# A change to a kernel

A Trainium2 kernel in raw Bass. Each change is traced through the code before it is run; then its result is given, and at the end why.

## The inputs

From the reference program:

~~~python
kernel_name = 'mk_early_fusion_d2_tok_img768_r4_3024fa'
~~~

The reference program's inputs, by name, type and shape:

~~~text
x: float32 [16, 3, 128, 128]
txt: float32 [16, 32, 192]
L0_tok_ln_weight: float32 [3840]
L0_tok_ln_bias: float32 [3840]
L0_tok_proj_weight: float32 [192, 3840]
L0_tok_proj_bias: float32 [192]
L0_attn_W_reduce: float32 [192, 96]
L0_attn_b_reduce: float32 [96]
L0_attn_W_qkv: float32 [96, 288]
L0_attn_b_qkv: float32 [288]
L0_attn_W_proj: float32 [96, 192]
L0_attn_b_proj: float32 [192]
L0_ffn_w_router: float32 [192, 8]
L0_ffn_wi: float32 [8, 192, 768]
L0_ffn_wo: float32 [8, 768, 192]
L1_attn_w_qkv: float32 [576, 192]
L1_attn_w_proj: float32 [192, 192]
L1_attn_b_proj: float32 [192]
L1_ffn_slot_params: float32 [192, 8, 4]
L1_ffn_scale: float32 []
L1_ffn_W_down: float32 [8, 192, 24]
L1_ffn_b_down: float32 [8, 24]
L1_ffn_W_up: float32 [8, 24, 192]
L1_ffn_b_up: float32 [8, 192]
~~~

## The kernel

This version passes the check below. Parts that the changes do not touch are left out, as marked.

~~~python
from contextlib import ExitStack
import concourse.bass as bass
from concourse import mybir
ALU = mybir.AluOpType
ACT = mybir.ActivationFunctionType
F32 = mybir.dt.float32
AX_X = mybir.AxisListType.X
B, C, IMG, PATCH = 16, 3, 128, 16
SIDE = IMG // PATCH
IMG_TOK = SIDE * SIDE
TXT_TOK = 32
N = IMG_TOK + TXT_TOK
D = 192
HD = D // 2
PAIRS = B // 2
# ... lines 16 to 28 left out
E, F = 8, 768
S = 2 * N
CAP = int(2 * 1.25 * S / E)
# ... lines 32 to 34 left out
NS, PS_, HS = 8, 4, 24
NP = NS * PS_
LN_EPS = 1e-5
L1_EPS = 1e-12
L2_EPS = 1e-6
TINY = 1e-18
# ... lines 41 to 47 left out
def build(nc, xin, xhalo, txt, wtok, wtok2, lnw, lnb, tokbias, consts, wred, bred, wqkv0, bqkv0, wproj0, bproj0,
          wrouter, wi, wo, wq1, wkv1, wproj1, bproj1, slots, lscale, wdown, bdown, wup, bup, out):
    with ExitStack() as ctx:
        def sb(name, shape, dt=F32):
            return ctx.enter_context(nc.sbuf_tensor("sb_" + name, shape, dt))
        sems = {}
        def sem(name):
            if name not in sems:
                sems[name] = ctx.enter_context(nc.semaphore(name))
            return sems[name]
        PS = ctx.enter_context(nc.psum_tensor("banks", [128, 8, 512], F32))
# ... lines 59 to 64 left out
        shared = sb("w_tok_e_out", [128, PAIRS * E // 2, D])
# ... lines 66 to 69 left out
        shared2 = sb("tok_xeT", [128, 2 * E * PAIRS * CAP])
        nx = 2 * KT * 128
        x_k = shared2[:, 0:nx].rearrange("k (q t n) -> k q t n", q=2, t=KT)
        x_sq = shared2[:, nx:2 * nx].rearrange("k (q t n) -> k q t n", q=2, t=KT)
        w_eff = shared2[:, 2 * nx:2 * nx + KT * (D + 1)].rearrange("k (t n) -> k t n", t=KT)
# ... lines 75 to 87 left out
        mv = sb("mv", [N, 4, 2])
        rs_tmp = sb("rs_tmp", [128, 8, 4])
        rs = sb("rs", [128, 4])
# ... lines 91 to 117 left out
        xeT = shared2[0:HD].rearrange("k (a e g c) -> k a e g c", a=2, e=E, g=PAIRS)
# ... lines 119 to 121 left out
        e_out = shared[:].rearrange("s (g e) d -> s g e d", g=PAIRS)
# ... lines 123 to 132 left out
        den = sb("den", [HD, 2, 6, 4])
        slot_raw = sb("slot_raw", [HD, 2, NP])
        slot_sq = sb("slot_sq", [HD, 2, NP])
        slot_n = sb("slot_n", [HD, 2, NP])
        slot_s = sb("slot_s", [HD, 6, 2 * PS_])
        l_scale = sb("l_scale", [HD, 1])
        w_down = sb("w_down", [HD, 2, D])
# ... lines 140 to 147 stand in the diff
        dspT = sb("dspT", [128, N])
        d_st = sb("d_st", [128, 3])
        dsp = sb("dsp", [N, 4 * NP])
        x_tT = shared3[:, 0:2 * B * NP].rearrange("k (a s) -> k a s", a=2)
        hidS = shared4[0:HD, 4608:4608 + 2 * B * NP].rearrange("k (a s) -> k a s", a=2)
        y_t = shared2[:, 0:4 * D].rearrange("s (j d) -> s j d", j=4)
        ident = const("ident")
# ... lines 155 to 157 left out
        def flip(dst, src):
            rows = src.shape[0]
            return nc.tensor.transpose(dst, src, ident[0:rows, 0:rows])
        block = ctx.enter_context(nc.Block())
        @block.sync
        def _(sp):
# ... lines 164 to 175 left out
            with sp.Fori(1, PAIRS // 2) as i:
                for q in range(2):
                    sp.wait_ge(sem("tok_ps"), i * 2 + (q - 1))
                    sp.dma_start(x_k[:, q, 0:KT - 1], xin[bass.ds(i * 2 + q, 1)]).then_inc(sem(f"x_in{q}"), 16)
                    sp.dma_start(x_k[0:HALO2, q, KT - 1], xhalo[bass.ds(i * 2 + q, 1)]).then_inc(sem(f"x_in{q}"), 16)
# ... lines 181 to 185 left out
            for dst, src in [(w_q1[:], wq1), (w_kv1[:], wkv1), (w_proj1[:], wproj1),
                             (b_proj1[:], bproj1.partition_broadcast(N)), (slot_raw[:], slots),
                             (l_scale[:], lscale.partition_broadcast(HD)), (w_down[:], wdown), (b_down[:], bdown),
                             (w_up[:], wup), (b_up[:], bup)]:
                sp.dma_start(dst, src).then_inc(sem("layer1_in"), 16)
            with sp.Fori(0, E // 2) as i:
                for q in range(2):
                    sp.wait_ge(sem("eo_ps"), i * 4 + 2 * q + 2)
                    sp.dma_start(wi_sl[:, q], wi[bass.ds(i * 2 + q, 1)]).then_inc(sem(f"wexp_in{q}"), 16)
                    sp.dma_start(wo_sl[:, q], wo[bass.ds(i * 2 + q, 1)]).then_inc(sem(f"wexp_in{q}"), 16)
# ... lines 196 to 201 left out
        def _(gp):
# ... lines 203 to 209 left out
            gp.tensor_copy(w_eff[:, :, D], const("mult")).then_inc(sem("mult_ready"), 1)
            gp.wait_ge(sem("attn0_in"), 16 * 7)
            def keep_normalized(i):
                gp.wait_ge(sem("r_xn"), i * 4 + 4)
                gp.tensor_copy(xn2_all[:, bass.ds(i * 4, 4), :], xnr[:]).then_inc(sem("r_kept"), 1)
            with gp.Fori(0, B // 4) as i:
                gp.wait_ge(sem("a_xn"), i * 4 + 4)
                for p in range(4):
                    hp = h_all[:, bass.ds(i * 4 + (4 + p), 1), :]
                    gp.tensor_tensor(hp, hp, b_proj0[:].unsqueeze(1), ALU.add).then_inc(sem("h_biased"), 1)
                keep_normalized(i)
            keep_normalized(B // 4)
            with gp.Fori(0, PAIRS // 2) as i:
                for q in range(2):
# ... lines 224 to 226 left out
                    gp.tensor_copy(x_disp[:, q], xn2[:, bass.ds(i * 4 + 2 * q, 2), :]).then_inc(sem("xdisp"), 1)
            gp.wait_ge(sem("layer1_in"), 16 * 10)
            gp.wait_ge(sem("xeT"), 2 * PAIRS + 4)
            gp.memset(shared3[:], 0.0).then_inc(sem("pads_zero"), 1)
            with gp.Fori(0, B // 4) as i:
                gp.wait_ge(sem("b_xn"), i * 4 + 4)
                for p in range(4):
                    hp = h[:, bass.ds(i * 4 + p, 1), :]
                    gp.tensor_tensor(hp, hp, b_proj1[:].unsqueeze(1), ALU.add).then_inc(sem("h_biased"), 1)
        @block.tensor
        def _(pe):
            pe.sem_inc(sem("disp_ps"), 4)
            pe.sem_inc(sem("eo_ps"), 4)
            pe.sem_inc(sem("b_h"), 2)
# ... lines 241 to 266 left out
                        mm = nc.tensor.matmul(PS[:, 2 + q, 200:201], x_sq[0:rows, q, t], const("mult")[0:rows, t:t + 1],
                                              start=(t == 0), stop=(t == KT - 1))
# ... lines 269 to 382 left out
            pe.wait_ge(sem("xeT"), 2 * PAIRS + 4)
# ... lines 384 to 406 left out
            pe.wait_ge(sem("layer1_in"), 16 * 10)
            def turn_comb(i):
                for q in range(2):
                    for p in range(2):
                        pe.wait_ge(sem("comb"), i * 4 + 2 * q + p + 1)
                        for ep in range(E // 2):
                            mm = flip(PS[:, 4 * q + p, ep * N:(ep + 1) * N],
                                      comb[:, q, p, 2 * ep:2 * ep + 2].rearrange("t e c -> t (e c)"))
                        mm.then_inc(sem("combT_ps"), 1)
            def combine(i):
                for q in range(2):
                    for p in range(2):
                        pe.wait_ge(sem("combT"), i * 4 + 2 * q + p + 1)
                        for ep in range(E // 2):
                            mm = nc.tensor.matmul(PS[0:N, 4 * q + 2, p * D:(p + 1) * D], combT[:, q, p, ep],
                                                  e_out[:, bass.ds(i * 2 + q, 1), ep].rearrange("s g d -> s (g d)"),
                                                  start=(ep == 0), stop=(ep == E // 2 - 1))
                    mm.then_inc(sem("moe_ps"), 1)
            def linear_inputs(i):
                for q in range(2):
                    pe.wait_ge(sem("b_xn"), i * 4 + 2 * q + 2)
                    for p in range(2):
                        for kh in range(2):
                            mm = flip(PS[0:HD, 4 * q + 3, (kh * 2 + p) * N:(kh * 2 + p + 1) * N],
                                      xn[:, 2 * q + p, kh * HD:(kh + 1) * HD])
                    mm.then_inc(sem("b_xnT_ps"), 1)
                for q in range(2):
                    pe.wait_ge(sem("b_xnT"), i * 2 + q + 1)
                    pe.wait_ge(sem("b_h"), i * 2 + q + 1)
                    for p in range(2):
                        for kh in range(2):
                            mm = nc.tensor.matmul(PS[0:N, 4 * q + p, 0:2 * D], xnT[:, q, kh, p * N:(p + 1) * N],
                                                  w_kv1[:, kh], start=(kh == 0), stop=(kh == 1))
                        mm.then_inc(sem("b_kv_ps"), 1)
                    for mh in range(2):
                        for kh in range(2):
                            mm = nc.tensor.matmul(PS[0:HD, 4 * q + 2, mh * 2 * N:(mh + 1) * 2 * N],
                                                  w_q1[:, kh, mh * HD:(mh + 1) * HD], xnT[:, q, kh],
                                                  start=(kh == 0), stop=(kh == 1))
# ... lines 446 to 477 left out
            LAST = B // 4 - 1
            turn_comb(0)
            combine(0)
            with pe.Fori(0, LAST) as i:
                linear_inputs(i)
                pe.wait_ge(sem("b_kv"), i * 4 + 4)
                pe.wait_ge(sem("b_absk"), i * 4 + 4)
                turn_comb(i + 1)
                keys_values(i)
                pe.wait_ge(sem("b_q1T"), i * 2 + 2)
                combine(i + 1)
                linear_outputs(i)
            linear_inputs(LAST)
# ... lines 491 to 524 stand in the diff
                    mm = nc.tensor.matmul(PS[0:HD, mh], w_down[:, kh, mh * HD:(mh + 1) * HD], x_tT[:, kh],
                                          start=(kh == 0), stop=(kh == 1))
                mm.then_inc(sem("s_hid_ps"), 1)
            pe.wait_ge(sem("s_hidm"), 2)
            for j in range(4):
                if j >= 2:
                    pe.wait_ge(sem("s_yt"), j - 1)
                for mh in range(2):
# ... lines 533 to 535 left out
            for b in range(B):
# ... lines 537 to 540 left out
                rows = slice(p * NP, (p + 1) * NP)
                nc.tensor.matmul(PS[0:N, 4 + b % 4, 0:D], cmbT[rows, j], y_t[rows, j], start=True,
                                 stop=True).then_inc(sem("s_y_ps"), 1)
        @block.scalar
        def _(act):
            def rsqrt_seed(var, tmp, dst, eps, done):
                nc.scalar.activation(tmp, var, ACT.Ln, bias=eps).then_inc(sem("act_ln"), 1)
                act.wait_ge(sem("act_ln"), done)
                return nc.scalar.activation(dst, tmp, ACT.Exp, scale=-0.5)
            act.sem_inc(sem("xeT"), 4)
            act.sem_inc(sem("hidT"), 2)
            eps = eps_col[:, 0:1]
            act.preload_act_table_set("natural_log_exp_and_others")
            act.wait_ge(sem("eps_ready"), 2)
            with act.Fori(0, PAIRS // 2) as i:
                for q in range(2):
# ... lines 557 to 560 left out
                    rsqrt_seed(tok_stat[:, 3:4], tok_stat[:, 4:5], tok_stat[:, 5:6], eps,
                               i * 2 + q + 1).then_inc(sem("tok_seed"), 1)
            LN0 = PAIRS
            act.wait_ge(sem("attn0_in"), 16 * 7)
            act.wait_ge(sem("pads_zero"), 4)
            def norm_seed(i):
                act.wait_ge(sem("a_mv"), i * 4 + 4)
                rsqrt_seed(mv[:, :, 1], rs_tmp[0:N, 0], rs_tmp[0:N, 1], eps[0:N],
                           i * 2 + LN0 + 1).then_inc(sem("a_seed"), 1)
            def route_seed(i):
                act.wait_ge(sem("r_mv"), i * 4 + 4)
                rsqrt_seed(mv[:, :, 1], rs_tmp[0:N, 0], rs_tmp[0:N, 1], eps[0:N],
                           i * 2 + LN0 + 2).then_inc(sem("r_seed"), 1)
            def route_drain(i):
                for q in range(2):
                    act.wait_ge(sem("r_xnT_ps"), i * 2 + q + 1)
                    nc.scalar.copy(xnT[:, q].rearrange("k a t -> k (a t)"), PS[0:HD, 4 * q + 3, 0:4 * N]
                                   ).then_inc(sem("r_xnT"), 1)
                for q in range(2):
                    act.wait_ge(sem("r_logit_ps"), i * 2 + q + 1)
                    nc.scalar.copy(logits_all[:, bass.ds(i * 4 + 2 * q, 2), :],
# ... lines 582 to 584 left out
            with act.Fori(0, B // 4) as i:
                for q in range(2):
                    act.wait_ge(sem("a_xnT_ps"), i * 2 + q + 1)
                    nc.scalar.copy(xnT[:, q].rearrange("k a t -> k (a t)"), PS[0:HD, 4 * q, 0:4 * N]).then_inc(sem("a_xnT"), 1)
                route_seed(i)
                for q in range(2):
                    act.wait_ge(sem("a_xr_ps"), i * 2 + q + 1)
                    nc.scalar.activation(xrT[:, q], PS[0:C1, 4 * q + 1, 0:2 * N], ACT.Identity, bias=b_red[:]
                                         ).then_inc(sem("a_xrT"), 1)
                    nc.scalar.activation(xr_rep[:, q], PS[0:C1, 4 * q + 1, 0:2 * N].rearrange("c (a t) -> c a t", t=SEG)
                                         .unsqueeze(2).to_broadcast([C1, 2 * SEGS, GRP, SEG]), ACT.Identity, bias=b_red[:]
                                         ).then_inc(sem("a_xrT"), 1)
                for q in range(2):
                    act.wait_ge(sem("a_kexp"), i * 2 + q + 1)
                    nc.scalar.activation(qT[:, q, :, :, 0:SEG],
                                         PS[0:C1, 4 * q, 0:2 * N].rearrange("c (p s t) -> c p s t", p=2, s=SEGS),
                                         ACT.Identity, bias=b_qkv0[:, 0:1]).then_inc(sem("a_qT"), 1)
                for q in range(2):
                    act.wait_ge(sem("a_sub"), i * 2 + q + 1)
                    nc.scalar.activation(prob[:, q], prob[:, q], ACT.Exp, scale=SCALE0).then_inc(sem("a_exp"), 1)
                route_drain(i)
                norm_seed(i + 1)
                for q in range(2):
                    for p in range(2):
                        act.wait_ge(sem("a_probT_ps"), i * 4 + 2 * q + p + 1)
                        nc.scalar.copy(probT[:, q, p].rearrange("k g t -> k (g t)"),
                                       PS[0:GRP * SEG, 4 * q + (0 if p else 3), 0:NGRP * 128]).then_inc(sem("a_probT"), 1)
                for q in range(2):
                    act.wait_ge(sem("a_oT_ps"), i * 2 + q + 1)
                    nc.scalar.activation(oT[:, q], PS[0:C1, 4 * q + 1, 0:2 * N], ACT.Identity, bias=b_qkv0[:, 2:3]
# ... lines 615 to 621 stand in the diff
                for q in range(2):
                    for dh in range(2):
                        act.wait_ge(sem("disp_ps"), i * 4 + 2 * q + dh + 5)
# ... lines 625 to 630 stand in the diff
                        act.wait_ge(sem("hid_ps"), i * 2 * FT + q * FT + f + 1)
                        if f == 0:
                            act.wait_ge(sem("eo_ps"), i * 4 + 2 * q + 2)
                        nc.scalar.activation(hidT[:, q, f], PS[:, f % 2, 0:SLOTS], ACT.Relu).then_inc(sem("hidT"), 1)
            def drain_comb(i):
                for q in range(2):
                    for p in range(2):
                        act.wait_ge(sem("combT_ps"), i * 4 + 2 * q + p + 1)
                        nc.scalar.copy(combT[:, q, p].rearrange("s e t -> s (e t)"), PS[:, 4 * q + p, 0:E // 2 * N]
                                       ).then_inc(sem("combT"), 1)
            def linear_seed(i):
                act.wait_ge(sem("b_mv"), i * 4 + 4)
                rsqrt_seed(mv[:, :, 1], rs_tmp[0:N, 0], rs_tmp[0:N, 1], eps[0:N], i + LN1 + 1).then_inc(sem("b_seed"), 1)
            def drain_inputs(i):
                for q in range(2):
# ... lines 646 to 651 stand in the diff
                        nc.scalar.activation(abs_k[:, q, p], PS[0:N, 4 * q + p, 0:D], ACT.Abs).then_inc(sem("b_absk"), 1)
                    act.wait_ge(sem("b_q_ps"), i * 2 + q + 1)
                    nc.scalar.copy(q1T[:, q].rearrange("k a t -> k (a t)"), PS[0:HD, 4 * q + 2, 0:4 * N]).then_inc(sem("b_q1T"), 1)
            def drain_outputs(i):
                for q in range(2):
# ... lines 657 to 696 stand in the diff
        @block.vector
        def _(ve):
            def refine(var, eps, seed, t, dst, base, per, i, k):
                def tick(ins, j):
                    ins.then_inc(sem("dve_newton"), 1)
                    ve.wait_ge(sem("dve_newton"), i * (4 * per) + (base + 4 * k + j))
                tick(ve.scalar_tensor_tensor(t[0], var, eps, seed, ALU.add, ALU.mult), 1)
                tick(ve.tensor_tensor(t[1], t[0], seed, ALU.mult), 2)
                tick(ve.tensor_scalar(t[2], t[1], -0.5, 1.5, ALU.mult, ALU.add), 3)
                tick(ve.tensor_tensor(dst, t[2], seed, ALU.mult), 4)
            ve.sem_inc(sem("e_out"), 4)
            ve.memset(eps_col[:, 0:1], LN_EPS).then_inc(sem("eps_ready"), 1)
# ... lines 709 to 712 left out
            for t in range(KT - 1):
                shifts = range(5 * t, 5 * t + 5) if t < KT_IN else range(5 * t, 5 * t + 1)
                for k in shifts:
# ... lines 716 to 718 left out
                    if k == shifts[0]:
                        ins = ve.tensor_scalar(dst, w_tok[:, k], ln_w[:, k:k + 1], None, ALU.mult)
                    else:
                        ve.wait_ge(sem("fold"), n)
                        ins = ve.scalar_tensor_tensor(dst, w_tok[:, k], ln_w[:, k:k + 1], dst, ALU.mult, ALU.add)
                    if k == shifts[-1]:
                        ins.then_inc(sem("w_eff"), 1)
                    else:
                        ins.then_inc(sem("fold"), 1)
                        n += 1
            ve.wait_ge(sem("wtok2_in"), 16)
            ve.tensor_scalar(w_eff[0:HALO2, KT - 1, 0:D], w_tok2[:], ln_w[0:HALO2, W_TILES:W_TILES + 1], None,
                             ALU.mult).then_inc(sem("w_eff"), 1)
            ve.wait_ge(sem("bias_row_ps"), 1)
            ve.wait_ge(sem("tokbias_in"), 16)
            ve.tensor_tensor(bias_row[:], PS[:, 0, 0:D], tok_bias[:], ALU.add).then_inc(sem("bias_row"), 1)
# ... lines 735 to 739 left out
            with ve.Fori(0, PAIRS // 2) as i:
                for q in range(2):
                    ps = PS[:, 2 + q]
                    ve.wait_ge(sem("tok_ps"), i * 2 + q + 1)
                    ve.tensor_scalar(st[:, 0:1], ps[:, D:D + 1], -1.0 / PATCH_DIM, None, ALU.mult).then_inc(sem("tok_m"), 1)
                    ve.tensor_scalar(st[:, 1:2], ps[:, 200:201], 1.0 / PATCH_DIM, None, ALU.mult).then_inc(sem("tok_m"), 1)
                    ve.wait_ge(sem("tok_m"), i * 6 + q * 3 + 2)
                    ve.tensor_tensor(st[:, 2:3], st[:, 0:1], st[:, 0:1], ALU.mult).then_inc(sem("tok_m"), 1)
                    ve.wait_ge(sem("tok_m"), i * 6 + q * 3 + 3)
                    ve.tensor_tensor(st[:, 3:4], st[:, 1:2], st[:, 2:3], ALU.subtract).then_inc(sem("tok_var"), 1)
                    ve.scalar_tensor_tensor(tok_mid[:], col_sum[:], st[:, 0:1], ps[:, 0:D], ALU.mult, ALU.add
                                            ).then_inc(sem("tok_mid"), 1)
                    ve.wait_ge(sem("tok_seed"), i * 2 + q + 1)
                    refine(st[:, 3:4], LN_EPS, st[:, 5:6], [st[:, 6:7], st[:, 7:8], st[:, 8:9]], st[:, 9:10], 0, 2, i, q)
                    ve.wait_ge(sem("tok_mid"), i * 2 + q + 3)
                    for p in range(2):
                        rows = slice(p * IMG_TOK, (p + 1) * IMG_TOK)
                        ve.scalar_tensor_tensor(h[0:IMG_TOK, bass.ds(i * 4 + 2 * q + p, 1), :].rearrange("t b d -> t (b d)"),
                                                tok_mid[rows], st[rows, 9:10], bias_row[rows], ALU.mult, ALU.add
                                                ).then_inc(sem("h_tok"), 1)
            NW0 = 4 * PAIRS
            def moments(i, np_, name, base, per, at=4):
                stand(ve)
                for p in range(np_):
                    ve.bn_stats(stat6[:, p], h_all[:, bass.ds(i * np_ + (at + p), 1), :].rearrange("t b d -> t (b d)")
                                ).then_inc(sem("stat6"), 1)
                for p in range(np_):
                    ve.wait_ge(sem("stat6"), i * per + (base + p + 1))
                    stand(ve)
                    ve.bn_aggr(mv[:, p], stat6[:, p]).then_inc(sem(name + "_mv"), 1)
            def normalize(i, np_, name, dst, scale, at=4):
                for p in range(np_):
                    ve.tensor_scalar(dst[:, p], h_all[:, bass.ds(i * np_ + (at + p), 1), :].rearrange("t b d -> t (b d)"),
                                     mv[:, p, 0:1], scale[0:N, p:p + 1], ALU.subtract, ALU.mult).then_inc(sem(name), 1)
            tmp4 = [rs_tmp[0:N, 2], rs_tmp[0:N, 3], rs_tmp[0:N, 4]]
# ... lines 775 to 777 left out
            hm = const("headmask", C1).unsqueeze(2).to_broadcast([C1, GRP, 2 * N])
            vm = const("vmask", GRP * SEG)
            every_key = [128, NGRP, 2 * GRP, SEG]
            def norm_rest(i):
                ve.wait_ge(sem("a_seed"), i + 1)
                refine(mv[:, :, 1], LN_EPS, rs_tmp[0:N, 1], tmp4, rs[0:N], NW0, 2, i, 0)
                normalize(i, 4, "a_xn", xn, rs)
            def route_norm(i):
                moments(i, 4, "r", 4, 8, at=0)
                ve.wait_ge(sem("r_seed"), i + 1)
                refine(mv[:, :, 1], LN_EPS, rs_tmp[0:N, 1], tmp4, rs[0:N], NW0, 2, i, 1)
                normalize(i, 4, "r_xn", xnr, rs, at=0)
            ve.wait_ge(sem("pads_zero"), 4)
            moments(0, 4, "a", 0, 8)
            norm_rest(0)
            with ve.Fori(0, B // 4) as i:
                route_norm(i)
                for q in range(2):
                    ve.wait_ge(sem("a_qk_ps"), i * 2 + q + 1)
                    ve.scalar_tensor_tensor(k_exp[:, q], PS[0:C1, 4 * q, 2 * N:4 * N].unsqueeze(1).to_broadcast([C1, GRP, 2 * N]),
                                            b_qkv0[:, 1:2], hm, ALU.add, ALU.mult).then_inc(sem("a_kexp"), 1)
                for q in range(2):
                    for p in range(2):
                        ve.wait_ge(sem("a_v_ps"), i * 4 + 2 * q + p + 1)
                        ve.tensor_tensor(v_exp[:, q, p].rearrange("k s (g c) -> k (s g) c", g=NGRP),
                                         PS[0:GRP * SEG, 4 * q + 2 + p, 0:SEGS * C1].rearrange("k (a c) -> k a c", c=32),
                                         vm.unsqueeze(1).to_broadcast([GRP * SEG, SEGS * NGRP, 32]), ALU.mult
                                         ).then_inc(sem("a_vexp"), 1)
                for q in range(2):
# ... lines 807 to 809 left out
                    ve.tensor_reduce(smax[:, q], s_ps, AX_X, ALU.max).then_inc(sem("a_max"), 1)
                    ve.wait_ge(sem("a_max"), i * 2 + q + 1)
                    ve.tensor_tensor(pr, s_ps, smax[:, q].unsqueeze(3).to_broadcast(every_key), ALU.subtract
                                     ).then_inc(sem("a_sub"), 1)
                moments(i + 1, 4, "a", 0, 8)
                for q in range(2):
                    pr = prob[:, q].rearrange("q g p (h k) -> q g (p h) k", k=SEG)
                    ve.wait_ge(sem("a_exp"), i * 2 + q + 1)
                    ve.tensor_reduce(ssum[:, q], pr, AX_X, ALU.add).then_inc(sem("a_sum"), 1)
                    ve.wait_ge(sem("a_sum"), i * 4 + 2 * q + 1)
                    ve.reciprocal(ssum[:, q], ssum[:, q]).then_inc(sem("a_sum"), 1)
                    ve.wait_ge(sem("a_sum"), i * 4 + 2 * q + 2)
                    ve.tensor_tensor(pr, pr, ssum[:, q].unsqueeze(3).to_broadcast(every_key), ALU.mult
# ... lines 823 to 825 left out
                for q in range(2):
                    ve.wait_ge(sem("a_proj_ps"), i * 2 + q + 1)
                    ve.wait_ge(sem("h_biased"), i * 4 + 4)
                    hp = h[:, bass.ds(i * 4 + 2 * q, 2), :]
                    ve.tensor_tensor(hp, hp, PS[0:N, 4 * q + 2, 0:2 * D].rearrange("t (p d) -> t p d", p=2), ALU.add
                                     ).then_inc(sem("a_h"), 1)
                ve.wait_ge(sem("r_kept"), i + 1)
# ... lines 833 to 839 stand in the diff
            def then(ins):
                step[0] += 1
                ins.then_inc(sem("r_step"), 1)
                ve.wait_ge(sem("r_step"), step[0])
            rev = const("rev", N).unsqueeze(1).to_broadcast([N, B, E])
            ve.wait_ge(sem("r_logit"), PAIRS + 2)
            then(ve.tensor_reduce(r_top[:, 0], logits[:], AX_X, ALU.max))
            ve.tensor_tensor(r_e[:, 0], logits[:], wide(r_top[:, 0]), ALU.subtract).then_inc(sem("r_shift"), 1)
            def pick(src, best, tmp, dst):
                then(ve.tensor_tensor(tmp, src, wide(best), ALU.is_equal))
                then(ve.tensor_tensor(tmp, tmp, rev, ALU.mult))
                then(ve.tensor_reduce(r_top[:, 1], tmp, AX_X, ALU.max))
                return ve.tensor_tensor(dst, tmp, wide(r_top[:, 1]), ALU.is_equal)
            then(pick(logits[:], r_top[:, 0], r_e[:, 5], r_e[:, 2]))
            then(ve.scalar_tensor_tensor(r_e[:, 3], r_e[:, 2], -3e38, logits[:], ALU.mult, ALU.add))
            then(ve.tensor_reduce(r_top[:, 2], r_e[:, 3], AX_X, ALU.max))
# ... lines 856 to 858 left out
            then(ve.tensor_reduce(r_top[:, 3], r_e[:, 1], AX_X, ALU.add))
            then(ve.reciprocal(r_top[:, 4], r_top[:, 3]))
            then(ve.tensor_tensor(r_e[:, 0], r_e[:, 1], wide(r_top[:, 4]), ALU.mult))
            then(ve.tensor_tensor(r_e[:, 5], r_e[:, 2], r_e[:, 4], ALU.add))
            then(ve.tensor_tensor(gate_of[:], r_e[:, 0], r_e[:, 5], ALU.mult))
            ve.wait_ge(sem("r_count_ps"), 1)
            count = PS[0:N, 3, 0:4 * PAIRS * E].rearrange("t (k p g e) -> t k g p e", k=2, p=2, g=PAIRS)
            four = lambda x: x.rearrange("t (g p) e -> t g p e", p=2)
            then(ve.tensor_tensor(four(r_e[:, 0]), four(r_e[:, 2]), count[:, 0], ALU.mult))
            then(ve.tensor_tensor(four(r_e[:, 1]), four(r_e[:, 4]), count[:, 1], ALU.mult))
            then(ve.scalar_tensor_tensor(slot_of[:], r_e[:, 0], -1.0, r_e[:, 1], ALU.add, ALU.add))
            iota = const("iota", N).unsqueeze(1).to_broadcast([N, E, CAP])
            def place(b):
                return slot_of[:, bass.ds(b, 1), :].rearrange("t b e -> t (b e)").unsqueeze(2).to_broadcast([N, E, CAP])
            with ve.Fori(0, PAIRS // 2) as i:
                for q in range(2):
                    ve.wait_ge(sem("disp_ps"), i * 4 + 2 * q + 2)
# ... lines 876 to 881 stand in the diff
                    for half in range(2):
                        ve.wait_ge(sem("eo_ps"), i * 4 + 2 * q + half + 5)
                        for z in range(2):
                            ve.tensor_copy(
                                e_out[64 * q:64 * q + CAP, half * 4 + z:half * 4 + z + 3:2, bass.ds(i, 1)].rearrange("s g e d -> s g (e d)"),
                                PS[64 * z:64 * z + CAP, 2 + half, 0:2 * D].rearrange("s (g d) -> s g d", g=2)
                            ).then_inc(sem("e_out"), 1)
            ve.wait_ge(sem("layer1_in"), 16 * 10)
            l1m = const("l1mask", HD)
            ve.wait_ge(sem("pads_zero"), 5)
            def build_comb(i):
                for q in range(2):
                    for p in range(2):
# ... lines 895 to 898 left out
                        g = gate_of[:, bass.ds(b, 1), :].rearrange("t b e -> t (b e)").unsqueeze(2).to_broadcast([N, E, CAP])
                        ve.tensor_tensor(cm, cm, g, ALU.mult).then_inc(sem("comb"), 1)
            def add_combined(i):
                for q in range(2):
                    ve.wait_ge(sem("moe_ps"), i * 2 + q + 1)
                    hp = h[:, bass.ds(i * 4 + 2 * q, 2), :]
                    ve.tensor_tensor(hp, hp, PS[0:N, 4 * q + 2, 0:2 * D].rearrange("t (p d) -> t p d", p=2), ALU.add
                                     ).then_inc(sem("moe_h"), 1)
                ve.wait_ge(sem("moe_h"), i * 2 + 2)
                moments(i, 4, "b", 2 * B + 8, 4)
                ve.wait_ge(sem("b_seed"), i + 1)
                refine(mv[:, :, 1], LN_EPS, rs_tmp[0:N, 1], tmp4, rs[0:N], NW1, 1, i, 0)
                normalize(i, 4, "b_xn", xn, rs)
            def linear_middle(i):
# ... lines 913 to 916 left out
                for q in range(2):
# ... lines 918 to 920 left out
                    for mh in range(2):
                        ve.tensor_reduce(dn[:, 0].rearrange("k (p a) -> k a p", a=2)[:, mh],
                                         q1T[:, q, mh].rearrange("k (p t) -> k p t", p=2), AX_X, ALU.add,
# ... lines 924 to 930 left out
                    ve.reciprocal(dn[:, 3:5], dn[:, 1:3]).then_inc(sem("b_den"), 1)
                    ve.wait_ge(sem("b_den"), c + 5)
                    ve.tensor_tensor(dn[:, 5], dn[:, 3], dn[:, 4], ALU.mult).then_inc(sem("b_den"), 1)
                    ve.wait_ge(sem("b_den"), c + 6)
                    for p in range(2):
                        for mh in range(2):
                            j = p * 2 + mh
                            ve.scalar_tensor_tensor(kv_bd[:, q, p, mh], PS[0:HD, 4 * q + 3, j * HD:(j + 1) * HD],
                                                    dn[:, 5, j:j + 1], l1m, ALU.mult, ALU.mult).then_inc(sem("b_kvbd"), 1)
            def add_projected(i):
                for q in range(2):
                    ve.wait_ge(sem("b_proj_ps"), i * 2 + q + 1)
                    ve.wait_ge(sem("h_biased"), i * 4 + (B + 4))
# ... lines 944 to 950 stand in the diff
                ve.wait_ge(sem("combT_ps"), i * 4 + 4)
                build_comb(i + 1)
# ... lines 953 to 1022 stand in the diff
                m = upm[:, mh * NS:(mh + 1) * NS].unsqueeze(2).to_broadcast([HD, NS, PS_]).unsqueeze(1)
                hv = hidS[:, mh].rearrange("k (b n s) -> k b n s", b=B, n=NS)
                for n in range(NS):
                    hn = hv[:, :, n]
                    ins = ve.tensor_scalar(hn, hn, upm[:, mh * NS + n:mh * NS + n + 1], None, ALU.mult)
                ins.then_inc(sem("s_hidm"), 1)
            for j in range(4):
                ve.wait_ge(sem("s_yt_ps"), j + 1)
                ve.tensor_tensor(y_t[:, j], PS[:, 2 + j % 2, 0:D], b_up[:], ALU.add).then_inc(sem("s_yt"), 1)
            for b in range(B):
                ve.wait_ge(sem("s_y_ps"), b + 1)
                ve.tensor_tensor(h[:, b], h[:, b], PS[0:N, 4 + b % 4, 0:D], ALU.add).then_inc(sem("y_added"), 1)
def constants():
# ... lines 1036 to 1044 left out
    c["upmask"] = np.concatenate([(r[:HD, None] // HS + mh * 4 == r[None, :NS]) for mh in range(2)], axis=1)
# ... lines 1046 to 1052 left out
    c["mult"] = m.T
# ... lines 1054 to 1061 left out
def kernel(**inputs):
# ... lines 1063 to 1074 left out
    xin = allk[:(KT - 1) * 128].reshape(KT - 1, 128, PAIRS, 128).transpose(2, 1, 0, 3)
    xhalo = allk[(KT - 1) * 128:].reshape(HALO2, PAIRS, 128).transpose(1, 0, 2)
# ... lines 1077 to 1122 left out
~~~

## The check

Each version is built for the chip and then run in the instruction-level simulator with its race detector on. The run must end, and the outputs must be finite and agree with the reference within bounds. A version can fail by a data race, a semaphore race, a deadlock, NaN or inf, wrong values, a read of memory that it has not written, or a refusal by the build. The simulator fills memory that was never written with NaN and refuses most reads of bytes that still belong to an earlier tile.

## Change 1, to the kernel above

~~~diff
--- before.py
+++ after.py
@@ -140,8 +140,9 @@
         b_down = sb("b_down", [HD, 2])
         w_up = sb("w_up", [HD, 2, D])
         b_up = sb("b_up", [128, D])
-        xs = shared2[0:N, 768:1536].rearrange("t (p d) -> t p d", p=4)
-        xsT = shared2[0:HD, 1536:1536 + 8 * N].rearrange("k (a t) -> k a t", a=2)
+        xs = shared2[0:N, 4 * D:20 * D].rearrange("t (r p d) -> t r p d", r=4, p=4)
+        xsT = shared2[0:HD, 20 * D:20 * D + 8 * N].rearrange("k (a t) -> k a t", a=2)
+        soft_st = sb("soft_rows_stat", [N, 12, 4])
         cmb = sb("cmb", [N, 4, NP])
         c_st = sb("c_st", [N, 3, 4])
         cmbT = sb("cmbT", [128, 4, N])
@@ -491,34 +492,49 @@
             keys_values(LAST)
             linear_outputs(LAST)
             pe.wait_ge(sem("slot_n"), 2)
-            with pe.Fori(0, 4) as i:
+            def soft_logits(j):
+                if j > 0:
+                    pe.wait_ge(sem("s_xsT"), 2 * j)
                 for p in range(4):
-                    pe.wait_ge(sem("s_xs"), i * 4 + p + 1)
+                    pe.wait_ge(sem("s_xs"), j * 4 + p + 1)
                     for kh in range(2):
-                        mm = flip(PS[0:HD, kh, p * N:(p + 1) * N], xs[:, p, kh * HD:(kh + 1) * HD])
+                        mm = flip(PS[0:HD, 2 + kh, p * N:(p + 1) * N], xs[:, j, p, kh * HD:(kh + 1) * HD])
                 mm.then_inc(sem("s_xsT_ps"), 1)
-                pe.wait_ge(sem("s_xsT"), i * 2 + 2)
+                pe.wait_ge(sem("s_xsT"), j * 2 + 2)
+                if j > 0:
+                    pe.wait_ge(sem("s_csub"), j)
+                    pe.wait_ge(sem("s_dexp"), j)
                 for p in range(4):
                     for kh in range(2):
-                        mm = nc.tensor.matmul(PS[0:N, 2, p * NP:(p + 1) * NP], xsT[:, kh, p * N:(p + 1) * N], slot_n[:, kh],
+                        mm = nc.tensor.matmul(PS[0:N, 0, p * NP:(p + 1) * NP], xsT[:, kh, p * N:(p + 1) * N], slot_n[:, kh],
                                               start=(kh == 0), stop=(kh == 1))
                 mm.then_inc(sem("s_log_ps"), 1)
                 for kh in range(2):
                     for p in range(4):
-                        mm = nc.tensor.matmul(PS[p * NP:(p + 1) * NP, 3, 0:N], slot_n[:, kh], xsT[:, kh, p * N:(p + 1) * N],
+                        mm = nc.tensor.matmul(PS[p * NP:(p + 1) * NP, 4, 0:N], slot_n[:, kh], xsT[:, kh, p * N:(p + 1) * N],
                                               start=(kh == 0), stop=(kh == 1), skip_group_check=True)
                 mm.then_inc(sem("s_logT_ps"), 1)
-                pe.wait_ge(sem("s_dspT"), i + 1)
-                flip(PS[0:N, 4, 0:128], dspT[:]).then_inc(sem("s_dsp_ps"), 1)
-                pe.wait_ge(sem("s_cmb"), i + 1)
-                flip(PS[:, 5, 0:N], cmb[:].rearrange("t p n -> t (p n)")).then_inc(sem("s_cmbT_ps"), 1)
-                pe.wait_ge(sem("s_dsp"), i + 1)
+            def soft_inputs(j):
+                pe.wait_ge(sem("s_dspT"), j + 1)
+                flip(PS[0:N, 5, 0:128], dspT[:]).then_inc(sem("s_dsp_ps"), 1)
+                pe.wait_ge(sem("s_cmb"), j + 1)
+                if j > 0:
+                    pe.wait_ge(sem("s_cmbT"), j)
+                flip(PS[:, 6, 0:N], cmb[:].rearrange("t p n -> t (p n)")).then_inc(sem("s_cmbT_ps"), 1)
+                pe.wait_ge(sem("s_dsp"), j + 1)
+                if j > 0:
+                    pe.wait_ge(sem("s_xtT"), j)
                 for p in range(4):
                     for dh in range(2):
-                        mm = nc.tensor.matmul(PS[0:HD, 6, dh * 128 + p * NP:dh * 128 + (p + 1) * NP],
-                                              xs[:, p, dh * HD:(dh + 1) * HD], dsp[:, p * NP:(p + 1) * NP],
+                        mm = nc.tensor.matmul(PS[0:HD, 7, dh * 128 + p * NP:dh * 128 + (p + 1) * NP],
+                                              xs[:, j, p, dh * HD:(dh + 1) * HD], dsp[:, p * NP:(p + 1) * NP],
                                               start=True, stop=True)
                 mm.then_inc(sem("s_xt_ps"), 1)
+            soft_logits(0)
+            for j in range(4):
+                if j < 3:
+                    soft_logits(j + 1)
+                soft_inputs(j)
             pe.wait_ge(sem("s_xtT"), 4)
             for mh in range(2):
                 for kh in range(2):
@@ -615,7 +631,7 @@
                                          ).then_inc(sem("a_oT"), 1)
             route_seed(B // 4)
             route_drain(B // 4)
-            LN1 = LN0 + 2 * (B // 4) + 2
+            LN1 = LN0 + 2 * (B // 4) + 3
             act.wait_ge(sem("r_shift"), 1)
             nc.scalar.activation(r_e[:, 1], r_e[:, 0], ACT.Exp).then_inc(sem("r_exp"), 1)
             with act.Fori(0, PAIRS // 2) as i:
@@ -625,6 +641,8 @@
                         nc.scalar.copy(xeT[:, dh, :, bass.ds(i * 2 + q, 1)].rearrange("k e g c -> k e (g c)"),
                                        PS[0:HD, 4 + 2 * q + dh, 0:E * CAP].rearrange("k (e c) -> k e c", e=E)
                                        ).then_inc(sem("xeT"), 1)
+            act.wait_ge(sem("slot_ss"), 1)
+            rsqrt_seed(slot_s[:, 0], slot_s[:, 1], slot_s[:, 2], 0.0, LN1).then_inc(sem("slot_seed"), 1)
             with act.Fori(0, E // 2) as i:
                 for q in range(2):
                     for f in range(FT):
@@ -646,6 +664,7 @@
                     act.wait_ge(sem("b_xnT_ps"), i * 2 + q + 1)
                     nc.scalar.copy(xnT[:, q].rearrange("k a t -> k (a t)"), PS[0:HD, 4 * q + 3, 0:4 * N]
                                    ).then_inc(sem("b_xnT"), 1)
+            def drain_keys(i):
                 for q in range(2):
                     for p in range(2):
                         act.wait_ge(sem("b_kv"), i * 4 + 2 * q + p + 1)
@@ -657,40 +676,50 @@
                     act.wait_ge(sem("b_oT_ps"), i * 2 + q + 1)
                     nc.scalar.copy(o1T[:, q].rearrange("k p a t -> k (p a t)"), PS[0:HD, 4 * q, 0:4 * N]
                                    ).then_inc(sem("b_o1T"), 1)
+            def soft_seed(j):
+                act.wait_ge(sem("s_var"), 2 * j + 2)
+                rsqrt_seed(soft_st[:, 0:2], soft_st[:, 2:4], soft_st[:, 4:6], 0.0, LN2 + j + 1).then_inc(sem("s_seed"), 1)
+            def soft_drain(j):
+                act.wait_ge(sem("s_dsp_ps"), j + 1)
+                if j > 0:
+                    act.wait_ge(sem("s_xt_ps"), j)
+                nc.scalar.copy(dsp[:], PS[0:N, 5, 0:128]).then_inc(sem("s_dsp"), 1)
+                act.wait_ge(sem("s_cmbT_ps"), j + 1)
+                nc.scalar.copy(cmbT[:, j], PS[:, 6, 0:N]).then_inc(sem("s_cmbT"), 1)
+                act.wait_ge(sem("s_xt_ps"), j + 1)
+                nc.scalar.copy(x_tT[:, :, j * 128:(j + 1) * 128], PS[0:HD, 7, 0:256].rearrange("k (a s) -> k a s", a=2)
+                               ).then_inc(sem("s_xtT"), 1)
             LAST = B // 4 - 1
+            LN2 = LN1 + B // 4
             drain_comb(0)
             linear_seed(0)
             with act.Fori(0, LAST) as i:
                 drain_inputs(i)
+                drain_keys(i)
                 drain_comb(i + 1)
                 drain_outputs(i)
                 linear_seed(i + 1)
             drain_inputs(LAST)
+            soft_seed(0)
+            drain_keys(LAST)
             drain_outputs(LAST)
-            LN2 = LN1 + B // 4
-            act.wait_ge(sem("slot_ss"), 1)
-            rsqrt_seed(slot_s[:, 0], slot_s[:, 1], slot_s[:, 2], 0.0, LN2 + 1).then_inc(sem("slot_seed"), 1)
-            LN3 = LN2 + 1
-            with act.Fori(0, 4) as i:
-                act.wait_ge(sem("s_mv"), i * 4 + 4)
-                rsqrt_seed(mv[:, :, 1], rs_tmp[0:N, 0], rs_tmp[0:N, 1], eps[0:N], i * 2 + LN3 + 1).then_inc(sem("s_seed"), 1)
-                act.wait_ge(sem("s_varmax"), i + 1)
-                rsqrt_seed(rs_tmp[0:N, 5], rs_tmp[0:N, 6], rs_tmp[0:N, 7], 0.0, i * 2 + LN3 + 2).then_inc(sem("s_seed"), 1)
-                act.wait_ge(sem("s_xsT_ps"), i + 1)
+            soft_seed(1)
+            for j in range(4):
+                act.wait_ge(sem("s_xsT_ps"), j + 1)
                 for kh in range(2):
-                    nc.scalar.copy(xsT[:, kh], PS[0:HD, kh, 0:4 * N]).then_inc(sem("s_xsT"), 1)
-                act.wait_ge(sem("s_dmax"), i + 1)
-                nc.scalar.activation(dspT[:], PS[:, 3, 0:N], ACT.Exp, bias=d_st[:, 0:1],
+                    nc.scalar.copy(xsT[:, kh], PS[0:HD, 2 + kh, 0:4 * N]).then_inc(sem("s_xsT"), 1)
+                if j < 2:
+                    soft_seed(j + 2)
+                if j > 0:
+                    soft_drain(j - 1)
+                act.wait_ge(sem("s_dmax"), j + 1)
+                if j > 0:
+                    act.wait_ge(sem("s_dsp_ps"), j)
+                nc.scalar.activation(dspT[:], PS[:, 4, 0:N], ACT.Exp, bias=d_st[:, 0:1],
                                      accum_out=d_st[:, 1:2]).then_inc(sem("s_dexp"), 1)
-                act.wait_ge(sem("s_csub"), i + 1)
+                act.wait_ge(sem("s_csub"), j + 1)
                 nc.scalar.activation(cmb[:], cmb[:], ACT.Exp).then_inc(sem("s_cexp"), 1)
-                act.wait_ge(sem("s_dsp_ps"), i + 1)
-                nc.scalar.copy(dsp[:], PS[0:N, 4, 0:128]).then_inc(sem("s_dsp"), 1)
-                act.wait_ge(sem("s_cmbT_ps"), i + 1)
-                nc.scalar.copy(cmbT[:, bass.ds(i, 1), :], PS[:, 5:6, 0:N]).then_inc(sem("s_cmbT"), 1)
-                act.wait_ge(sem("s_xt_ps"), i + 1)
-                nc.scalar.copy(x_tT[:, :, bass.ds(i * 128, 128)], PS[0:HD, 6, 0:256].rearrange("k (a s) -> k a s", a=2)
-                               ).then_inc(sem("s_xtT"), 1)
+            soft_drain(3)
             for mh in range(2):
                 act.wait_ge(sem("s_hid_ps"), mh + 1)
                 nc.scalar.activation(hidS[:, mh], PS[0:HD, mh], ACT.Gelu, bias=b_down[:, mh:mh + 1]).then_inc(sem("s_gelu"), 1)
@@ -833,7 +862,7 @@
                 ve.wait_ge(sem("r_xnT_ps"), i * 2 + 2)
                 ve.wait_ge(sem("a_h"), i * 2 + 2)
             route_norm(B // 4)
-            NW1 = NW0 + 8 * (B // 4) + 8
+            NW1 = NW0 + 8 * (B // 4) + 12
             def wide(x):
                 return x.unsqueeze(2).to_broadcast([N, B, E])
             step = [0]
@@ -876,6 +905,28 @@
                     for p in range(2):
                         ve.tensor_tensor(onehot[:, q, p].rearrange("t (e c) -> t e c", e=E), iota,
                                          place(i * 4 + (2 * q + p)), ALU.is_equal).then_inc(sem("onehot"), 1)
+            ve.wait_ge(sem("layer1_in"), 16 * 10)
+            ve.tensor_tensor(slot_sq[:], slot_raw[:], slot_raw[:], ALU.mult).then_inc(sem("slot_step"), 1)
+            ve.wait_ge(sem("slot_step"), 1)
+            ve.tensor_reduce(slot_s[:, 3].rearrange("k (a s) -> k a s", a=2),
+                             slot_sq[:].rearrange("k a (n s) -> k a s n", n=NS), AX_X, ALU.add).then_inc(sem("slot_step"), 1)
+            ve.wait_ge(sem("slot_step"), 2)
+            ve.tensor_scalar(slot_s[:, 0], slot_s[:, 3], TINY, None, ALU.max).then_inc(sem("slot_ss"), 1)
+            ve.wait_ge(sem("slot_seed"), 1)
+            refine(slot_s[:, 0], 0.0, slot_s[:, 2], [slot_s[:, 4], slot_s[:, 5], slot_s[:, 1]], slot_s[:, 4], NW1 - 4, 0, 0, 0)
+            ve.tensor_tensor(slot_s[:, 5], slot_s[:, 3], slot_s[:, 4], ALU.mult).then_inc(sem("slot_step"), 1)
+            ve.wait_ge(sem("slot_step"), 3)
+            ve.tensor_scalar(slot_s[:, 1], slot_s[:, 5], L2_EPS, None, ALU.add).then_inc(sem("slot_step"), 1)
+            ve.wait_ge(sem("slot_step"), 4)
+            ve.reciprocal(slot_s[:, 2], slot_s[:, 1]).then_inc(sem("slot_step"), 1)
+            ve.wait_ge(sem("slot_step"), 5)
+            ve.tensor_scalar(slot_s[:, 5], slot_s[:, 2], l_scale[:], None, ALU.mult).then_inc(sem("slot_step"), 1)
+            ve.wait_ge(sem("slot_step"), 6)
+            for a in range(2):
+                ve.tensor_tensor(slot_n[:, a].rearrange("k (n s) -> k n s", n=NS),
+                                 slot_raw[:, a].rearrange("k (n s) -> k n s", n=NS),
+                                 slot_s[:, 5, a * PS_:(a + 1) * PS_].unsqueeze(1).to_broadcast([HD, NS, PS_]), ALU.mult
+                                 ).then_inc(sem("slot_n"), 1)
             ve.wait_ge(sem("pads_zero"), 4)
             with ve.Fori(0, E // 2) as i:
                 for q in range(2):
@@ -944,7 +995,49 @@
                     hp = h[:, bass.ds(i * 4 + 2 * q, 2), :]
                     ve.tensor_tensor(hp, hp, PS[0:N, 4 * q + 1, 0:2 * D].rearrange("t (p d) -> t p d", p=2), ALU.add
                                      ).then_inc(sem("b_h"), 1)
+            def soft_rows(j):
+                ve.wait_ge(sem("b_h"), 2 * j + 4)
+                moments(j, 4, "s", 3 * B + 8, 4)
+                ve.wait_ge(sem("s_mv"), j * 4 + 4)
+                ve.tensor_scalar(soft_st[:, 0], mv[:, :, 1], LN_EPS, None, ALU.add).then_inc(sem("s_var"), 1)
+                ve.tensor_scalar(soft_st[:, 1], mv[:, :, 1], TINY, None, ALU.max).then_inc(sem("s_var"), 1)
+                ve.wait_ge(sem("s_var"), 2 * j + 2)
+                ve.wait_ge(sem("s_seed"), j + 1)
+                refine(soft_st[:, 0:2], 0.0, soft_st[:, 4:6],
+                       [soft_st[:, 6:8], soft_st[:, 8:10], soft_st[:, 10:12]], soft_st[:, 2:4], NW2, 1, j, 0)
+                def tick(ins, k):
+                    ins.then_inc(sem("s_scale"), 1)
+                    ve.wait_ge(sem("s_scale"), j * 5 + k)
+                tick(ve.tensor_tensor(soft_st[:, 6], mv[:, :, 1], soft_st[:, 3], ALU.mult), 1)
+                tick(ve.scalar_tensor_tensor(soft_st[:, 7], soft_st[:, 6], float(D) ** 0.5, soft_st[:, 2], ALU.mult, ALU.mult), 2)
+                tick(ve.tensor_scalar(soft_st[:, 8], soft_st[:, 7], L2_EPS, None, ALU.add), 3)
+                tick(ve.reciprocal(soft_st[:, 9], soft_st[:, 8]), 4)
+                tick(ve.tensor_tensor(soft_st[:, 10], soft_st[:, 9], soft_st[:, 2], ALU.mult), 5)
+                normalize(j, 4, "s_xs", xs[:, j], soft_st[:, 10])
+            def soft_weights(j):
+                log = PS[0:N, 0, 0:4 * NP].rearrange("t (p n) -> t p n", p=4)
+                ve.wait_ge(sem("s_log_ps"), j + 1)
+                ve.tensor_reduce(c_st[:, 0], log, AX_X, ALU.max).then_inc(sem("s_soft"), 1)
+                ve.wait_ge(sem("s_soft"), j * 4 + 1)
+                if j > 0:
+                    ve.wait_ge(sem("s_cmbT_ps"), j)
+                ve.tensor_tensor(cmb[:], log, c_st[:, 0].unsqueeze(2).to_broadcast([N, 4, NP]), ALU.subtract
+                                 ).then_inc(sem("s_csub"), 1)
+                ve.wait_ge(sem("s_logT_ps"), j + 1)
+                ve.tensor_reduce(d_st[:, 0:1], PS[:, 4, 0:N], AX_X, ALU.max, negate=True).then_inc(sem("s_dmax"), 1)
+                ve.wait_ge(sem("s_dexp"), j + 1)
+                ve.reciprocal(d_st[:, 2:3], d_st[:, 1:2]).then_inc(sem("s_soft"), 1)
+                ve.wait_ge(sem("s_soft"), j * 4 + 2)
+                ve.tensor_scalar(dspT[:], dspT[:], d_st[:, 2:3], None, ALU.mult).then_inc(sem("s_dspT"), 1)
+                ve.wait_ge(sem("s_cexp"), j + 1)
+                ve.tensor_reduce(c_st[:, 1], cmb[:], AX_X, ALU.add).then_inc(sem("s_soft"), 1)
+                ve.wait_ge(sem("s_soft"), j * 4 + 3)
+                ve.reciprocal(c_st[:, 2], c_st[:, 1]).then_inc(sem("s_soft"), 1)
+                ve.wait_ge(sem("s_soft"), j * 4 + 4)
+                ve.tensor_tensor(cmb[:], cmb[:], c_st[:, 2].unsqueeze(2).to_broadcast([N, 4, NP]), ALU.mult
+                                 ).then_inc(sem("s_cmb"), 1)
             LAST = B // 4 - 1
+            NW2 = NW1 + 4 * (B // 4)
             build_comb(0)
             add_combined(0)
             with ve.Fori(0, LAST) as i:
@@ -953,70 +1046,15 @@
                 linear_middle(i)
                 add_combined(i + 1)
                 add_projected(i)
+            soft_rows(0)
             linear_middle(LAST)
+            soft_rows(1)
             add_projected(LAST)
-            NW2 = NW1 + 4 * (B // 4)
-            ve.tensor_tensor(slot_sq[:], slot_raw[:], slot_raw[:], ALU.mult).then_inc(sem("slot_step"), 1)
-            ve.wait_ge(sem("slot_step"), 1)
-            ve.tensor_reduce(slot_s[:, 3].rearrange("k (a s) -> k a s", a=2),
-                             slot_sq[:].rearrange("k a (n s) -> k a s n", n=NS), AX_X, ALU.add).then_inc(sem("slot_step"), 1)
-            ve.wait_ge(sem("slot_step"), 2)
-            ve.tensor_scalar(slot_s[:, 0], slot_s[:, 3], TINY, None, ALU.max).then_inc(sem("slot_ss"), 1)
-            ve.wait_ge(sem("slot_seed"), 1)
-            refine(slot_s[:, 0], 0.0, slot_s[:, 2], [slot_s[:, 4], slot_s[:, 5], slot_s[:, 1]], slot_s[:, 4], NW2, 0, 0, 0)
-            NW3 = NW2 + 4
-            ve.tensor_tensor(slot_s[:, 5], slot_s[:, 3], slot_s[:, 4], ALU.mult).then_inc(sem("slot_step"), 1)
-            ve.wait_ge(sem("slot_step"), 3)
-            ve.tensor_scalar(slot_s[:, 1], slot_s[:, 5], L2_EPS, None, ALU.add).then_inc(sem("slot_step"), 1)
-            ve.wait_ge(sem("slot_step"), 4)
-            ve.reciprocal(slot_s[:, 2], slot_s[:, 1]).then_inc(sem("slot_step"), 1)
-            ve.wait_ge(sem("slot_step"), 5)
-            ve.tensor_scalar(slot_s[:, 5], slot_s[:, 2], l_scale[:], None, ALU.mult).then_inc(sem("slot_step"), 1)
-            ve.wait_ge(sem("slot_step"), 6)
-            for a in range(2):
-                ve.tensor_tensor(slot_n[:, a].rearrange("k (n s) -> k n s", n=NS),
-                                 slot_raw[:, a].rearrange("k (n s) -> k n s", n=NS),
-                                 slot_s[:, 5, a * PS_:(a + 1) * PS_].unsqueeze(1).to_broadcast([HD, NS, PS_]), ALU.mult
-                                 ).then_inc(sem("slot_n"), 1)
-            ve.wait_ge(sem("b_h"), PAIRS + 2)
-            tmp4 = [rs_tmp[0:N, 2], rs_tmp[0:N, 3], rs_tmp[0:N, 4]]
-            with ve.Fori(0, 4) as i:
-                moments(i, 4, "s", 3 * B + 8, 4)
-                ve.wait_ge(sem("s_mv"), i * 4 + 4)
-                ve.tensor_scalar(rs_tmp[0:N, 5], mv[:, :, 1], TINY, None, ALU.max).then_inc(sem("s_varmax"), 1)
-                ve.wait_ge(sem("s_varmax"), i + 1)
-                ve.wait_ge(sem("s_seed"), i * 2 + 2)
-                refine(mv[:, :, 1], LN_EPS, rs_tmp[0:N, 1], tmp4, rs[0:N], NW3, 2, i, 0)
-                refine(rs_tmp[0:N, 5], 0.0, rs_tmp[0:N, 7], tmp4, rs_tmp[0:N, 6], NW3, 2, i, 1)
-                def tick(ins, j):
-                    ins.then_inc(sem("s_scale"), 1)
-                    ve.wait_ge(sem("s_scale"), i * 5 + j)
-                tick(ve.tensor_tensor(rs_tmp[0:N, 2], mv[:, :, 1], rs_tmp[0:N, 6], ALU.mult), 1)
-                tick(ve.scalar_tensor_tensor(rs_tmp[0:N, 3], rs_tmp[0:N, 2], float(D) ** 0.5, rs[0:N], ALU.mult, ALU.mult), 2)
-                tick(ve.tensor_scalar(rs_tmp[0:N, 4], rs_tmp[0:N, 3], L2_EPS, None, ALU.add), 3)
-                tick(ve.reciprocal(rs_tmp[0:N, 2], rs_tmp[0:N, 4]), 4)
-                tick(ve.tensor_tensor(rs_tmp[0:N, 3], rs_tmp[0:N, 2], rs[0:N], ALU.mult), 5)
-                normalize(i, 4, "s_xs", xs, rs_tmp[:, 3])
-                log = PS[0:N, 2, 0:4 * NP].rearrange("t (p n) -> t p n", p=4)
-                ve.wait_ge(sem("s_log_ps"), i + 1)
-                ve.tensor_reduce(c_st[:, 0], log, AX_X, ALU.max).then_inc(sem("s_soft"), 1)
-                ve.wait_ge(sem("s_soft"), i * 4 + 1)
-                ve.tensor_tensor(cmb[:], log, c_st[:, 0].unsqueeze(2).to_broadcast([N, 4, NP]), ALU.subtract
-                                 ).then_inc(sem("s_csub"), 1)
-                ve.wait_ge(sem("s_logT_ps"), i + 1)
-                ve.tensor_reduce(d_st[:, 0:1], PS[:, 3, 0:N], AX_X, ALU.max, negate=True).then_inc(sem("s_dmax"), 1)
-                ve.wait_ge(sem("s_dexp"), i + 1)
-                ve.reciprocal(d_st[:, 2:3], d_st[:, 1:2]).then_inc(sem("s_soft"), 1)
-                ve.wait_ge(sem("s_soft"), i * 4 + 2)
-                ve.tensor_scalar(dspT[:], dspT[:], d_st[:, 2:3], None, ALU.mult).then_inc(sem("s_dspT"), 1)
-                ve.wait_ge(sem("s_cexp"), i + 1)
-                ve.tensor_reduce(c_st[:, 1], cmb[:], AX_X, ALU.add).then_inc(sem("s_soft"), 1)
-                ve.wait_ge(sem("s_soft"), i * 4 + 3)
-                ve.reciprocal(c_st[:, 2], c_st[:, 1]).then_inc(sem("s_soft"), 1)
-                ve.wait_ge(sem("s_soft"), i * 4 + 4)
-                ve.tensor_tensor(cmb[:], cmb[:], c_st[:, 2].unsqueeze(2).to_broadcast([N, 4, NP]), ALU.mult
-                                 ).then_inc(sem("s_cmb"), 1)
-                ve.wait_ge(sem("s_xt_ps"), i + 1)
+            soft_rows(2)
+            soft_weights(0)
+            soft_rows(3)
+            for j in range(1, 4):
+                soft_weights(j)
             upm = const("upmask", HD)
             for mh in range(2):
                 ve.wait_ge(sem("s_gelu"), mh + 1)
~~~

### Trace

1. The hunks, in order.
 - Views: `xs` becomes four groups, `xsT` moves, `soft_st` is added.
 - PE: the `Fori(0, 4)` becomes `soft_logits(j)` and `soft_inputs(j)`, interleaved. Banks 0,1 / 2 / 3 / 4 / 5 / 6 become 2,3 / 0 / 4 / 5 / 6 / 7.
 - ACT: `LN1` +1, slot seed moved before the experts, `drain_inputs` split into `drain_inputs` and `drain_keys`, new `soft_seed` and `soft_drain`, `LN2` moved.
 - DVE: `NW1` +4, slot block moved before the expert drains, new `soft_rows` and `soft_weights`, `soft_rows(0)` and `(1)` placed around `linear_middle(LAST)`, old loop removed.

2. Space. CAP = int(2.5*192/8) = 60, so `shared2` has 2*8*8*60 = 7680 columns. `y_t` takes 0:768, `xs` 768:3840 (4*4*192 = 3072), `xsT` 3840:4608 (8*96 = 768). These are disjoint and in bounds. `soft_st` adds 12*4*4 = 192 bytes per partition; the total cannot be formed.

3. Who else lives in `shared2` when `soft_rows(0)` writes `xs`? The printed tenants are the token tiles and `xeT`. PE reads `xeT` for the hidden products. DVE drained all of `e_out` after `eo_ps`, whose matmuls follow those reads, and this precedes `soft_rows(0)` on DVE. Lines 119-132 hide other views, so whether a layer-1 buffer sits at 768:4608 cannot be seen.

4. `act_ln` counts. LN0 = 8. `norm_seed(4)` waits 17 and `route_seed(4)` waits 18. The slot seed passes `LN1` = 8+8+3 = 19. `linear_seed(0..3)` waits 20..23. `LN2` = 23, so `soft_seed(0..3)` waits 24..27. The ACT order is slot, linear 0..3, then soft 0..3: exact.

5. `dve_newton`. NW0 = 32, and routing plus attention give 5*8 = 40, reaching 72. Slot base `NW1 - 4` = 76-4 = 72, so its waits are 73..76. The b refinements reach 92 = `NW2`. The s refinements use per=1 and reach 108: exact. `stat6`: a and r give 40, b starts at 2B+8 = 40 and ends at 56, s starts at 3B+8 = 56. All four `add_combined` calls precede `soft_rows(0)`.

6. Can the slot block deadlock on `layer1_in` 160? SP issues those ten DMAs before its expert-weight loop, whose first wait is `eo_ps` 2, already met by the preset of 4. All eight experts are loaded there or later, so the layer-1 loads cannot need expert results without stalling the passing order too. Lines 181-185 are hidden but can only wait on earlier phases. DVE then waits `slot_seed`. ACT reaches it after the `xeT` drain, which needs one-hots that DVE has already produced. `slot_raw`, `slot_sq`, `slot_n`, `slot_s` and `l_scale` are separate tensors, and `l_scale` and `slot_raw` are covered by the same wait.

7. Is `h` final when `soft_rows(j)` reads it? It waits `b_h` 2j+4. The preset is 2 and each `add_projected` adds 2. After the loop (i = 0..2) `b_h` = 8, enough for j=0 (4), j=1 (6) and j=2 (8). j=3 needs 10 and runs after `add_projected(LAST)`. The GpSimd bias for rows 12..15 touches other rows than 0..3; rows already projected passed `h_biased`.

8. `mv` shared with ACT: `linear_seed(3)` reads it, and `add_combined(3)` waited `b_seed` 4 before `soft_rows(0)` rewrites it. The new seed reads `soft_st`, not `mv`.

9. `soft_st`. Rows 0,1 are written before `s_var` 2j+2; ACT writes 2:4 and 4:6; `s_seed` j+1 orders them before `refine`. `refine` writes 6:12, then 2:4. Row 2 holds rsqrt(var+eps) and row 3 rsqrt(max(var, TINY)). The ticks give var*row3, times sqrt(D)*row2, plus L2_EPS, reciprocal, times row2, as in the removed code. For j+1, ACT writes 2:4 only after `s_var`, issued after tick 5 of j was waited. `scale[0:N, p:p+1]` fits [N,4].

10. ACT and DVE around LAST. ACT: `drain_inputs(3)`, `soft_seed(0)`, `drain_keys(3)`, `drain_outputs(3)`, `soft_seed(1)`. DVE: `soft_rows(0)`, `linear_middle(3)`, `soft_rows(1)`, `add_projected(3)`. `drain_inputs(3)` needs transposes fed by `add_combined(3)`, already done. `soft_seed(0)` needs `s_var` 2, given by DVE before it waits. `drain_outputs(3)` needs `linear_middle(3)`, which is ahead of `soft_rows(1)`. No cycle.

11. Soft phase by hand.
 - ACT j=0 waits `s_xsT_ps` 1. PE gives it after `linear_outputs(3)` with `s_xs` 4 and `slot_n` 2. ACT copies, then `soft_seed(2)` waits `s_var` 6 from `soft_rows(2)`.
 - DVE `soft_weights(0)` gets `s_log_ps` 1; `s_dexp` 1 and `s_cexp` 1 follow.
 - PE `soft_logits(1)`: `s_xsT` 2, `s_xs` 8, then `s_xsT` 4 from ACT j=1, which comes after its j=0 exponentials.
 - ACT `soft_seed(3)` meets `soft_rows(3)`. `soft_drain(0)` meets PE `soft_inputs(0)`: `s_dsp_ps` 1, `s_dsp` 1, `s_cmbT_ps` 1, `s_xt_ps` 1.
 - Middle j=2: PE flips with `s_xsT` 4 and waits 6; ACT copies before `soft_drain(1)`. `s_csub` 2 and `s_dexp` 2 come from weights 1. PE then runs `soft_inputs(1)`.
 - Last: `soft_logits(3)`, `soft_inputs(2)`, ACT exponentials 3, `soft_inputs(3)`, `soft_drain(3)`. `s_xtT` reaches 4. It closes.

12. Banks within the phase. Banks 2,3 reuse waits `s_xsT` 2j. Bank 0 waits `s_csub` j, after both DVE reads. Bank 4 waits `s_dexp` j, itself after `s_dmax`. Bank 5 was released by `s_dsp` j in the preceding `soft_inputs`. Bank 6 waits `s_cmbT`, bank 7 `s_xtT`.

13. Banks at entry. `soft_logits(0)` may now overlap `add_projected(3)`, which reads banks 1 and 5; the early writes are to 2, 3, 0 and 4. Bank 3 was read by DVE for `kv_bd`, which the output products consume. Bank 2 was copied to `q1T`, read before `kv_bd`. Banks 0 and 4 were copied to `o1T`, consumed by the projection. The exact PE waits are in lines 446-477. Bank 5 is first written after `s_dspT` 1, after `add_projected(3)` on DVE.

14. SBUF reuse. `xsT`: ACT rewrites it after `s_xsT_ps` j+1, which follows the j-1 matmuls; the Trainium skill's TensorE page says matmuls complete in program order. `dspT` waits `s_dsp_ps` j, `cmb` waits `s_cmbT_ps` j, `dsp` waits `s_xt_ps` j. `d_st[:, 0:1]` is rewritten after `s_dexp`. `x_tT` is first written after `s_xt_ps` 1, long after the `comb` work.

15. Tail. The hidden products use banks 0,1 after `s_xtT` 4, which implies `s_cmb` 4. `y_t` does not meet `xs`. Operands keep their old engines and spaces.

16. Weighing: no printed fault is found. The riskiest access is the early `xs` write into `shared2` during layer 1; for `xeT` it is closed by `ve.wait_ge(sem("eo_ps"), i * 4 + 2 * q + half + 5)`, while hidden aliases remain a residual risk. The early PSUM writes are closed by the bank renumbering. A pass is forecast.

Verdict before the run: it passes the check (chance of passing: 86 in 100).

### Result

The version passed the check.

## Why change 1 passed

A near version deadlocked:

~~~text
DeadlockException: Deadlock detected!
simulate(): machine quiescent with 27 timeline(s) still parked — deadlock:
  core 0 I-1312: parked on SemWait { wait: SyncWait { sync_type: semaphore, id: 180, ant_name: Some("s_xsT"), wait_mode: sem_ge_imm, wait_value: Some(4), wait_reg: None }, receive_overhead_ns: 12 }
  core 0 I-149: parked on SemWait { wait: SyncWait { sync_type: semaphore, id: 116, ant_name: Some("y_added"), wait_mode: sem_ge_imm, wait_value: Some(4), wait_reg: None }, receive_overhead_ns: 0 }
[cut]
~~~

From that version to this one:

~~~diff
--- before.py
+++ after.py
@@ -709,4 +709,6 @@
                 for kh in range(2):
                     nc.scalar.copy(xsT[:, kh], PS[0:HD, 2 + kh, 0:4 * N]).then_inc(sem("s_xsT"), 1)
+                if j < 2:
+                    soft_seed(j + 2)
                 if j > 0:
                     soft_drain(j - 1)
@@ -718,6 +720,4 @@
                 act.wait_ge(sem("s_csub"), j + 1)
                 nc.scalar.activation(cmb[:], cmb[:], ACT.Exp).then_inc(sem("s_cexp"), 1)
-                if j < 2:
-                    soft_seed(j + 2)
             soft_drain(3)
             for mh in range(2):
~~~

The tightest place is the cycle between ACT and DVE over the seeds. DVE runs `soft_rows(2)` before `soft_weights(0)`, and `soft_rows(2)` waits for `s_seed` 3. ACT therefore has to issue `soft_seed(2)` before `act.wait_ge(sem("s_dmax"), j + 1)` at j=0, since only `soft_weights(0)` raises `s_dmax` to 1. The passing version puts `if j < 2: soft_seed(j + 2)` right after the `xsT` copies. `soft_seed(3)` at j=1 likewise precedes `soft_drain(0)` and the wait for `s_dmax` 2, while DVE runs `soft_rows(3)` before `soft_weights(1)`.

The near version had the seed after the `cmb` exponential. There ACT waits for `s_dmax` 1, DVE waits for `s_seed` 3, and neither moves. ACT never reaches the j=1 copies, so `s_xsT` stays at 2. I-1312, parked on `s_xsT` 4, is likely PE in `soft_logits(1)`. I-149, on `y_added` 4, is likely an output store behind it. The message as cut does not show the ACT and DVE pair; the code gives it.

The deciding rule comes from the code: each engine's waits block its later instructions, so the two orders must agree.

On a chip. No chip run of this version is shown, and a pass in the simulator leaves that open.

The trace in hindsight. The forecast was right. Step 11 decided it: it has ACT copy, "then `soft_seed(2)` waits `s_var` 6 from `soft_rows(2)`", before `soft_weights(0)` is served. It did not say that the same seed placed after the wait for `s_dmax` 1 would close a cycle, and step 16 ranked the `xs` write as riskiest instead.

Step 11 is loose in one place: "`s_csub` 2 and `s_dexp` 2 come from weights 1". DVE increments only `s_csub`; ACT increments `s_dexp`, after `s_dmax` 2 from `soft_weights(1)`. The order still closes.

Steps 3 and 13 rested partly on left-out lines, and step 6 partly on an inference about hidden waits. The pass settles these doubts for the simulator only. The counts in steps 4, 5 and 7 recount correctly.

To carry over. When a software pipeline in raw semaphores moves one engine's stage ahead, write both engines' orders side by side and check that each request is served before the server blocks on something the requester issues later.
